# A change to a kernel

A Trainium2 kernel in Tile. Each change is traced through the code before it is run; then its result is given, and at the end why.

## The inputs

From the reference program:

~~~python
kernel_name = 'mk_seq_preln_d1_jaxref_r4_3f6865'
~~~

The reference program's inputs, by name, type and shape:

~~~text
L0_attn_x: float32 [8, 1024, 256]
L0_attn_Wq: float32 [256, 256]
L0_attn_bq: float32 [256]
L0_attn_Wk: float32 [256, 256]
L0_attn_bk: float32 [256]
L0_attn_Wv: float32 [256, 256]
L0_attn_bv: float32 [256]
L0_attn_Wo: float32 [256, 256]
L0_attn_bo: float32 [256]
L0_attn_dp_w1: float32 [256, 128]
L0_attn_dp_b1: float32 [128]
L0_attn_ln_g: float32 [128]
L0_attn_ln_b: float32 [128]
L0_attn_dp_w2: float32 [128, 1]
L0_attn_dp_b2: float32 [1]
L0_attn_g_w1: float32 [1, 16]
L0_attn_g_b1: float32 [16]
L0_attn_g_w2: float32 [16, 1]
L0_attn_g_b2: float32 [1]
L0_ffn_gate_w: float32 [8, 256]
L0_ffn_gate_bias: float32 [8]
L0_ffn_w1: float32 [8, 128, 256]
L0_ffn_w2: float32 [8, 256, 128]
L0_ffn_w3: float32 [8, 128, 256]
L0_ffn_shared_gate_w: float32 [256, 256]
L0_ffn_shared_up_w: float32 [256, 256]
L0_ffn_shared_down_w: float32 [256, 256]
~~~

## The kernel

This version passes the check below. Parts that the changes do not touch are left out, as marked.

~~~python
from collections import deque
from contextlib import ExitStack
import concourse.bass as bass
import concourse.tile as tile
from concourse import mybir
from concourse._compat import with_exitstack
from concourse.masks import make_identity
F32 = mybir.dt.float32
F32R = mybir.dt.float32r
BF16 = mybir.dt.bfloat16
I32 = mybir.dt.int32
AF = mybir.ActivationFunctionType
ALU = mybir.AluOpType
AX = mybir.AxisListType
# ... lines 15 to 21 stand in the diff
NG, HG, HP = 4, 4, 32
NT = S // P
KC = E // P
H1 = 128
GH = 16
NE, FF, SH = 8, 128, 256
# ... lines 28 to 39 stand in the diff
NP3 = 3
# ... lines 41 to 46 stand in the diff
for _n, _k in _VEC:
    VEC[_n] = (NVEC, NVEC + _k)
    NVEC += _k
@with_exitstack
def layer_kernel(ctx: ExitStack, tc: tile.TileContext, x, wqk, bqk, wvh, wo, vec,
                 gate_w, we, out):
    nc = tc.nc
    const = ctx.enter_context(tc.tile_pool(name="const", bufs=1))
    stat = ctx.enter_context(tc.tile_pool(name="stat", bufs=2))
    dram = ctx.enter_context(tc.tile_pool(name="dram", bufs=1, space=DRAM))
    ident = const.tile([P, P], F32, name="ident")
    make_identity(nc, ident)
    nhalf = const.tile([P, NT], F32, name="nhalf")
    nc.gpsimd.memset(nhalf, -0.5)
    before = const.tile([P, NE, NE], F32, name="before")
    nc.gpsimd.memset(before, 1.0)
    nc.gpsimd.affine_select(out=before, in_=before, pattern=[[1, NE], [-1, NE]],
                            compare_op=ALU.is_gt, fill=0.0, base=0, channel_multiplier=0)
    def rows(ap):
        return ap.rearrange("(c p) m -> p c m", p=P)
    def half(ap, m):
        b, hf = divmod(m, 2)
        return ap[b, hf * HB : (hf + 1) * HB, :].rearrange("(t p) e -> p t e", p=P)
    vec_sb = const.tile([P, NVEC], F32, name="vec_sb")
    nc.scalar.dma_start(vec_sb, vec.partition_broadcast(P))
    def par(name):
        a, z = VEC[name]
        return vec_sb[:, a:z]
    def moments(src, n, name, tag, pool):
        st = stat.tile([P, n, 6], F32, name=f"st_{name}", tag="st")
        mv = stat.tile([P, n, 2], F32, name=f"mv_{name}", tag="mv")
        for t in range(n):
            nc.vector.bn_stats(st[:, t, :], src[:, t, :])
        for t in range(n):
            nc.vector.bn_aggr(mv[:, t, :], st[:, t, :])
        ss = pool.tile([P, 2, n], F32, name=f"ss_{name}", tag=tag)
        nc.vector.tensor_scalar(ss[:, 0], mv[:, :, 1], EPS, None, ALU.add)
        nc.gpsimd.tensor_tensor(ss[:, 0], ss[:, 0], nhalf[:, :n], ALU.pow)
        nc.vector.scalar_tensor_tensor(ss[:, 1], mv[:, :, 0], -1.0, ss[:, 0], ALU.mult, ALU.mult)
        return ss
    def normed(dst, src, ss, t):
        nc.scalar.activation(dst, src, AF.Identity, bias=ss[:, 1, t : t + 1], scale=ss[:, 0, t : t + 1])
    def layer_norm(src, dst, n, name):
        ss = moments(src, n, name, "ss", stat)
        for t in range(n):
            normed(dst[:, t, :], src[:, t, :], ss, t)
    def three(ps, w, x, n=KC):
        k = 0
        for c in range(n):
            (wh, wl), (xh, xl) = w(c), x(c)
            for a, v in ((wh, xh), (wh, xl), (wl, xh)):
                nc.tensor.matmul(ps, lhsT=a, rhs=v, start=(k == 0), stop=(k == 3 * n - 1))
                k += 1
    def cut(ps, pool, shape, name, tag):
        hi = pool.tile(shape, F32R, name=f"{name}_h", tag=f"{tag}_h")
        lo = pool.tile(shape, F32R, name=f"{name}_l", tag=f"{tag}_l")
# ... lines 103 to 120 stand in the diff
    nc.gpsimd.memset(maskw, 0.0)
    nc.gpsimd.affine_select(out=maskw, in_=maskw, pattern=[[-1, HB]], compare_op=ALU.is_ge,
                            fill=MASKED, base=HB - P, channel_multiplier=1)
    def split_weights(src, n, m, name):
        raw = exq.tile([P, n, m], F32, name=f"raw_{name}", tag="ex")
        nc.scalar.dma_start(raw, src)
        hi = acon.tile([P, n, m], F32R, name=f"hi_{name}")
        lo = acon.tile([P, n, m], F32R, name=f"lo_{name}")
        nc.scalar.copy(hi, raw)
        nc.gpsimd.tensor_tensor(lo, raw, hi.bitcast(F32), ALU.subtract)
        return hi, lo
    wqk_s = split_weights(rows(wqk), KC, 2 * E, "wqk")
    bqk_sb = acon.tile([P, 4], F32, name="bqk_sb")
    nc.scalar.dma_start(bqk_sb, bqk)
# ... lines 135 to 169 stand in the diff
    for q, k in zip(qst, kst):
        nc.vector.memset(q[KQ:], 0.0)
        nc.gpsimd.memset(k[KQ:], 1.0)
    vs = [acon.tile([P, NT, NH, DH + 1], F32, name=f"v{n}") for n in range(2)]
    for v in vs:
# ... lines 175 to 181 stand in the diff
        dr = stat.tile([P, NT], F32, name=f"dr_{b}", tag="dr")
        for hf in range(2):
            xb = one.tile([P, 4, E], F32, name=f"x_{b}_{hf}", tag="x")
            nc.sync.dma_start(xb, half(x, 2 * b + hf))
            yield
            layer_norm(xb, xb, 4, f"x{b}_{hf}")
            yield
            xh = one.tile([P, KC, HB], F32R, name=f"xh_{b}_{hf}", tag="xh")
            xl = one.tile([P, KC, HB], F32R, name=f"xl_{b}_{hf}", tag="xl")
            for c in range(KC):
                pt = ps_ms.tile([P, HB], F32, name=f"pt_{b}_{hf}_{c}", tag="ms")
                for t in range(4):
                    nc.tensor.transpose(pt[:, t * P : (t + 1) * P], xb[:, t, c * P : (c + 1) * P], ident)
                nc.scalar.copy(xh[:, c, :], pt)
                nc.vector.tensor_tensor(xl[:, c, :], pt, xh[:, c, :].bitcast(F32), ALU.subtract)
                yield
            for j in (2, 0, 3, 1):
                col = slice(j * P, (j + 1) * P)
                pp = ps_ms.tile([P, HB], F32, name=f"pp_{b}_{hf}_{j}", tag="ms")
                three(pp, lambda c: (wqk_s[0][:, c, col], wqk_s[1][:, c, col]),
                      lambda c: (xh[:, c, :], xl[:, c, :]), KC)
                pr = two.tile([P, NP3, HB], BF16, name=f"pr_{b}_{hf}_{j}", tag="pr")
                rest = one.tile([P, HB], F32, name=f"rest_{b}_{hf}_{j}", tag="rest")
                bias = bqk_sb[:, j : j + 1]
                nc.scalar.activation(pr[:, 0, :], pp, AF.Identity, bias=bias)
                nc.vector.scalar_tensor_tensor(rest, pp, bias, pr[:, 0, :], ALU.add, ALU.subtract)
                nc.scalar.copy(pr[:, 1, :], rest)
                nc.gpsimd.tensor_tensor(pr[:, 2, :], rest, pr[:, 1, :], ALU.subtract)
# ... lines 210 to 215 left out
                pv = ps_ms.tile([P, E + H1], F32, name=f"pv_{b}_{n}", tag="ms")
# ... lines 217 to 223 left out
            def wide(name):
# ... lines 225 to 234 left out
        def small(name):
            return par(name).unsqueeze(1).broadcast_to([P, NT, GH])
# ... lines 237 to 243 left out
        nc.scalar.activation(gate, gate, AF.Tanh, bias=par("g_b2"))
# ... lines 245 to 252 left out
    def load(b, g):
        qs, ks = stacks(b, g)
        r = slice((g % 2) * HG * DH, (g % 2 + 1) * HG * DH)
        for dst, part, j in ((ks, KPART, 2 + g // 2), (qs, QPART, g // 2)):
            src = parts_of[b][j][r].rearrange("(i d) k s -> d k i s", d=DH)
            for n, k in enumerate(part):
                nc.scalar.dma_start(dst[n * DH : (n + 1) * DH], src[:, k])
    def maxima(b, g):
# ... lines 261 to 263 left out
        for t in range(NT):
# ... lines 265 to 274 left out
            for i in range(HG):
# ... lines 276 to 280 left out
                if (t % 4, i) == (3, HG - 1):
                    hf = t // 4
                    shift(b, g, hf, mx[:, :, 4 * hf : 4 * hf + 4], m2[:, :, 4 * hf : 4 * hf + 4])
                yield
    def shift(b, g, hf, mx, m2):
        qs, _ = stacks(b, g)
# ... lines 287 to 295 left out
        pt = ps_ms.tile([P, P], BF16, name=f"mt_{b}_{g}_{hf}", tag="ms")
# ... lines 297 to 302 left out
    def exponentials(b, g, qh, t, nxt):
# ... lines 304 to 306 left out
        ex = exq.tile([P, HG, HB], F32, name=f"ex_{b}_{g}_{qh}_{t}", tag="ex")
        for i in range(HG):
            sc = ps_ex.tile([P, HB], F32, name=f"sk_{b}_{g}_{qh}_{t}_{i}", tag="ex")
# ... lines 310 to 313 left out
        if c0 == t * P:
            nc.gpsimd.affine_select(out=ex[:, :, :P], in_=ex[:, :, :P], pattern=[[0, HG], [1, P]],
                                    compare_op=ALU.is_ge, fill=0.0, base=0, channel_multiplier=-1)
# ... lines 317 to 322 left out
    def normalise(b, g, qh):
# ... lines 324 to 326 left out
        if g == 0:
            o_of[b, qh] = one.tile([P, 4, NH, DH], F32, name=f"o_{b}_{qh}", tag=f"o{qh}")
        o = o_of[b, qh]
        pn = ps_ms.tile([P, 4, HG, HP], F32, name=f"pn_{b}_{g}_{qh}", tag="ms")
        for t in range(4):
            nc.tensor.transpose(pn[:, t], avs[:, t * P : (t + 1) * P], ident)
        rec = two.tile([P, 4, HG, 1], F32, name=f"rec_{b}_{g}_{qh}", tag="rec")
        nc.vector.reciprocal(rec, pn[:, :, :, 0:1])
        for t in range(4):
            nc.vector.tensor_tensor(o[:, t, g * HG : (g + 1) * HG, :], pn[:, t, :, 1 : DH + 1],
                                    rec[:, t].broadcast_to([P, HG, DH]), ALU.mult)
        yield
    def project(b):
        ss_of[b] = []
        for hf in range(2):
            xr = one.tile([P, 4, E], F32, name=f"xr_{b}_{hf}", tag="xr")
            nc.sync.dma_start(xr, half(x, 2 * b + hf))
            nc.gpsimd.tensor_tensor(xr, xr, par("bo").unsqueeze(1).broadcast_to([P, 4, E]), ALU.add)
            oT = one.tile([P, KC, HB], F32, name=f"oT_{b}_{hf}", tag="oT")
            o = o_of[b, hf].rearrange("p t h d -> p t (h d)")
            for c in range(KC):
                pt = ps_ms.tile([P, HB], F32, name=f"po_{b}_{hf}_{c}", tag="ms")
                for t in range(4):
                    nc.tensor.transpose(pt[:, t * P : (t + 1) * P], o[:, t, c * P : (c + 1) * P], ident)
                nc.scalar.copy(oT[:, c, :], pt)
            yield
            for t2 in range(2):
                po = ps_ms.tile([P, 2, E], F32, name=f"pw_{b}_{hf}_{t2}", tag="ms")
                for t in range(2):
                    tok = slice((2 * t2 + t) * P, (2 * t2 + t + 1) * P)
                    for c in range(KC):
                        nc.tensor.matmul(po[:, t, :], lhsT=oT[:, c, tok], rhs=wo_sb[:, c, :],
                                         start=(c == 0), stop=(c == KC - 1))
# ... lines 360 to 574 stand in the diff
    class Background:
        def __init__(self):
            self.queue = deque()
            self.pending = 0.0
        def add(self, gen, rate, first=False):
            (self.queue.appendleft if first else self.queue.append)((gen, rate))
        def step(self):
            if not self.queue:
                self.pending = 0.0
                return
            self.pending += self.queue[0][1]
            while self.pending >= 1 and self.queue:
                self.pending -= 1
                self.piece()
        def piece(self):
            try:
                next(self.queue[0][0])
            except StopIteration:
                self.queue.popleft()
# ... lines 594 to 600 stand in the diff
    load(0, 0)
    load(0, 1)
    run(maxima(0, 0))
# ... lines 604 to 609 stand in the diff
            qh, t, ex = late.popleft()
            weigh(b, g, qh, t, ex)
            if t == ORDER[qh][-1]:
                gen = normalise(b, g, qh)
                next(gen)
                near.add(gen, 1, True)
        for n, (qh, t) in enumerate(STEPS):
            late.append((qh, t, exponentials(b, g, qh, t, nxt)))
            if len(late) > LAG:
# ... lines 619 to 625 stand in the diff
                load(*units[k + 2])
        while late:
            weigh_next()
        run(nxt)
# ... lines 630 to 636 stand in the diff
    from concourse.bass_utils import run_bass_kernel_spmd
    def attn(name):
        return np.asarray(inputs["L0_attn_" + name])
    def ffn(name):
        return np.asarray(inputs["L0_ffn_" + name])
    vec = {k: (ffn(k) if k == "gate_bias" else attn(k)).reshape(-1) for k, _ in _VEC}
    w1, w3 = (np.concatenate([ffn(r), ffn("shared_" + s).reshape(-1, FF, E)]) for r, s in (("w1", "gate_w"), ("w3", "up_w")))
    w2 = np.concatenate([ffn("w2"), ffn("shared_down_w").reshape(E, -1, FF).transpose(1, 0, 2)])
    w13 = np.concatenate([w1.transpose(0, 2, 1), w3.transpose(0, 2, 1)], axis=2)
    arrays = {
        "x": attn("x"),
        "wqk": np.concatenate([attn("Wq"), attn("Wk")], axis=1),
        "bqk": np.concatenate([attn("bq"), attn("bk")]).reshape(4, P).T,
        "wvh": np.concatenate([attn("Wv"), attn("dp_w1")], axis=1),
        "wo": attn("Wo"),
        "vec": np.concatenate([vec[k] for k, _ in _VEC]),
        "gate_w": ffn("gate_w").T,
        "we": np.concatenate([w13.reshape(NX, KC, P, 2 * FF).transpose(0, 2, 1, 3).reshape(NX, P, KC * 2 * FF),
                              w2.transpose(0, 2, 1)], axis=2),
# ... lines 656 to 658 left out
    for name, a in arrays.items():
        a = np.ascontiguousarray(a)
        feed[f"in_{name}"] = a
        args.append(nc.dram_tensor(f"in_{name}", a.shape, mybir.dt.from_np(a.dtype), kind="ExternalInput").ap())
    args.append(nc.dram_tensor("out", (B, S, E), F32, kind="ExternalOutput").ap())
# ... lines 664 to 667 left out
~~~

## The check

Each version is built for the chip and then run in the instruction-level simulator with its race detector on. The run must end, and the outputs must be finite and agree with the reference within bounds. A version can fail by a data race, a semaphore race, a deadlock, NaN or inf, wrong values, a read of memory that it has not written, or a refusal by the build. The simulator fills memory that was never written with NaN and refuses most reads of bytes that still belong to an earlier tile. Tile gives a tile its slot at its first write; tiles of one tag take their slots in the order in which the code first writes them, while other ready work may be reordered; a deadlock over slots is found when the kernel is built. The race detector takes semaphore waits and drains, with what follows from them, as order. Queue order serves between TensorE's matmuls and transposes, except in the row-tile case below; on another engine it does not order a compute instruction's write after an earlier compute instruction's read, whatever the distance. It also counts as data races, when nothing orders them, two engines on one PSUM bank and 32-partition quadrant, reads included; two matmuls from different row tiles of one tiling mode into one bank and quadrant; and two Pool instructions in which different Q7 cores both read or both write the same 16 partitions, the cores being counted from each operand's start partition. A wait on an engine's compute instruction covers its earlier compute instructions. Most reads of SBUF or PSUM bytes last written under another tensor's name are refused, padding included.

## Change 1, to the kernel above

~~~diff
--- before.py
+++ after.py
@@ -15,7 +15,6 @@
 PSUM = bass.MemoryType.PSUM
 DRAM = bass.MemoryType.DRAM
 P = 128
-LOG_P = 7
 HB = 512
 B, S, E = 8, 1024, 256
 NH, DH = 16, 16
@@ -28,12 +27,13 @@
 EPS = 1e-5
 DATA = mybir.DependencyInfo(mybir.DependencyClass.Sync, mybir.DependencyReason.DATA)
 NX = NE + SH // FF
-SETTLE = 10
+GROUPS = ((0, 1, 2, 3), (4, 5), (6, 7))
+LOG_BS = 8
+BS = 1 << LOG_BS
+LOADS = 4
 LAG = 2
 PROLOGUE_RATE = 1.0
-FFN_RATE = 2.5
 WE = KC * 2 * FF + E
-NBLK = ((2 * S + NE * (P - 1)) // P + 1) // 2 * 2
 ORDER = ((0, 1, 2, 3), (4, 0, 5, 1, 6, 2, 7, 3))
 MASKED = -1e30
 LOWEST = -3e38
@@ -41,6 +41,8 @@
 QPART = (0, 0, 0, 1, 1, 2)
 KPART = (0, 1, 2, 0, 1, 0)
 KQ = len(QPART) * DH
+def nblk(g):
+    return (2 * S * len(GROUPS[g]) + NE * (BS - 1)) // BS
 _VEC = [("dp_b1", H1), ("ln_g", H1), ("ln_b", H1), ("dp_w2", H1), ("g_w1", GH), ("g_b1", GH),
         ("g_w2", GH), ("bo", E), ("bv", E), ("gate_bias", NE), ("dp_b2", 1), ("g_b2", 1)]
 VEC, NVEC = {}, 0
@@ -103,18 +105,20 @@
         nc.scalar.copy(hi, ps)
         nc.vector.tensor_tensor(lo, ps, hi.bitcast(F32), ALU.subtract)
         return hi, lo
-    acon = ctx.enter_context(tc.tile_pool(name="acon", bufs=1))
-    two = ctx.enter_context(tc.tile_pool(name="two", bufs=2))
-    exq = ctx.enter_context(tc.tile_pool(name="exq", bufs=3))
-    one = ctx.enter_context(tc.tile_pool(name="one", bufs=1))
-    fw = ctx.enter_context(tc.tile_pool(name="fw", bufs=2))
-    fx = ctx.enter_context(tc.tile_pool(name="fx", bufs=1))
-    fwt = ctx.enter_context(tc.tile_pool(name="fwt", bufs=3))
-    adr = ctx.enter_context(tc.tile_pool(name="adr", bufs=2, space=DRAM))
-    ps_ex = ctx.enter_context(tc.tile_pool(name="ps_ex", bufs=2, space=PSUM))
-    ps_mx = ctx.enter_context(tc.tile_pool(name="ps_mx", bufs=3, space=PSUM))
-    ps_av = ctx.enter_context(tc.tile_pool(name="ps_av", bufs=1, space=PSUM))
-    ps_ms = ctx.enter_context(tc.tile_pool(name="ps_ms", bufs=2, space=PSUM))
+    x1s = [dram.tile([NT, P, E], F32, name=f"x1_{b}") for b in range(B)]
+    xn_d = [dram.tile([nblk(g) * BS, E], F32, name=f"xn_d{g}") for g in range(len(GROUPS))]
+    y_d = [dram.tile([nblk(g) * BS, E], F32, name=f"y_d{g}") for g in range(len(GROUPS))]
+    ss_of = {}
+    att = ExitStack()
+    acon = att.enter_context(tc.tile_pool(name="acon", bufs=1))
+    two = att.enter_context(tc.tile_pool(name="two", bufs=2))
+    exq = att.enter_context(tc.tile_pool(name="exq", bufs=3))
+    one = att.enter_context(tc.tile_pool(name="one", bufs=1))
+    adr = att.enter_context(tc.tile_pool(name="adr", bufs=2, space=DRAM))
+    ps_ex = att.enter_context(tc.tile_pool(name="ps_ex", bufs=2, space=PSUM))
+    ps_mx = att.enter_context(tc.tile_pool(name="ps_mx", bufs=3, space=PSUM))
+    ps_av = att.enter_context(tc.tile_pool(name="ps_av", bufs=1, space=PSUM))
+    ps_ms = att.enter_context(tc.tile_pool(name="ps_ms", bufs=2, space=PSUM))
     ident_b = acon.tile([P, P], BF16, name="ident_b")
     make_identity(nc, ident_b)
     maskw = acon.tile([P, HB], BF16, name="maskw")
@@ -135,35 +139,6 @@
     wvh_s = split_weights(rows(wvh), KC, E + H1, "wvh")
     wo_sb = acon.tile([P, KC, E], F32, name="wo_sb")
     nc.scalar.dma_start(wo_sb, rows(wo))
-    gw_s = split_weights(rows(gate_w), KC, NE, "gw")
-    wtab = dram.tile([NX * P, 2, WE], F32, name="wtab")
-    for e in range(NX):
-        raw = exq.tile([P, WE], F32, name=f"raw_e{e}", tag="ex")
-        nc.scalar.dma_start(raw, we[e])
-        nc.gpsimd.tensor_scalar(raw[:, KC * 2 * FF :], raw[:, KC * 2 * FF :], 0.5, None, ALU.mult)
-        wt = fwt.tile([P, 2, WE], F32R, name=f"wt_e{e}", tag="wt")
-        nc.scalar.copy(wt[:, 0], raw)
-        nc.gpsimd.tensor_tensor(wt[:, 1], raw, wt[:, 0].bitcast(F32), ALU.subtract)
-        nc.scalar.dma_start(wtab[e * P : (e + 1) * P], wt.bitcast(F32))
-    earlier = acon.tile([P, P], BF16, name="earlier")
-    nc.gpsimd.memset(earlier, 1.0)
-    nc.gpsimd.affine_select(out=earlier, in_=earlier, pattern=[[1, P]], compare_op=ALU.is_gt, fill=0.0,
-                            base=0, channel_multiplier=-1)
-    ones = acon.tile([P, P], BF16, name="ones")
-    nc.gpsimd.memset(ones, 1.0)
-    starts = acon.tile([1, NBLK], F32, name="starts")
-    for j in range(NBLK):
-        nc.gpsimd.memset(starts[:, j : j + 1], float(j * P))
-    x1s = [dram.tile([NT, P, E], F32, name=f"x1_{b}") for b in range(B)]
-    xn_s = [dram.tile([NT, P, E], F32, name=f"xn_{b}") for b in range(B)]
-    xn_d = [dram.tile([NBLK * P, E], F32, name=f"xn_d{n}") for n in range(2)]
-    y_d = [dram.tile([NBLK * P, E], F32, name=f"y_d{n}") for n in range(2)]
-    zero = exq.tile([P, HG * HB], F32, name="zero", tag="ex")
-    nc.gpsimd.memset(zero, 0.0)
-    for d in xn_d:
-        for j in range(0, NBLK, 8):
-            n = min(8, NBLK - j)
-            nc.scalar.dma_start(d[j * P : (j + n) * P].rearrange("(p j) e -> p (j e)", p=P), zero[:, : n * E])
     NS = 3
     qst = [acon.tile([P, HG, S], BF16, name=f"qst{n}") for n in range(NS)]
     kst = [acon.tile([P, HG, S], BF16, name=f"kst{n}") for n in range(NS)]
@@ -175,7 +150,7 @@
         nc.gpsimd.memset(v[:, :, :, 0:1], 1.0)
     av = ps_av.tile([P, HB], F32, name="av")
     nc.vector.memset(av, 0.0)
-    parts_of, o_of, ss_of = {}, {}, {}
+    parts_of, o_of = {}, {}
     def prologue(b):
         parts_of[b] = [adr.tile([P, NP3, S], BF16, name=f"pd_{b}_{j}", tag=f"pd{j}") for j in range(4)]
         v = vs[b % 2]
@@ -360,215 +335,8 @@
                 nc.vector.tensor_tensor(xr[:, 2 * t2 : 2 * t2 + 2, :], xr[:, 2 * t2 : 2 * t2 + 2, :], po, ALU.add)
                 yield
             nc.sync.dma_start(x1s[b][4 * hf : 4 * hf + 4].rearrange("t p e -> p t e"), xr)
-            ss_of[b].append(moments(xr, 4, f"y{b}_{hf}", f"ssy{hf}", fw))
-            yield
-        ffn.add(shared(b), FFN_RATE)
-    def pair(tag, name):
-        return fw.tile([P, 2, E], F32, name=f"{tag}_{name}", tag=tag)
-    def turned(src, n, name, tag):
-        pt = ps_ms.tile([P, n, P], F32, name=f"pt_{name}", tag="ms")
-        for c in range(n):
-            nc.tensor.transpose(pt[:, c, :], src[:, c * P : (c + 1) * P], ident)
-        return cut(pt, fx if tag == "xt" else fw, [P, n, P], name, tag)
-    def hidden(xts, wts, name):
-        pg = ps_ms.tile([P, 2, 2, FF], F32, name=f"pg_{name}", tag="ms")
-        for k, (xt, wt) in enumerate(zip(xts, wts)):
-            w13 = wt[:, :, : KC * 2 * FF].rearrange("p k (c m) -> p k c m", c=KC)
-            three(pg[:, k], lambda c: (xt[0][:, c], xt[1][:, c]), lambda c: (w13[:, 0, c], w13[:, 1, c]))
-        th = fw.tile([P, 2, FF], F32, name=f"th_{name}", tag="th")
-        nc.scalar.activation(th, pg[:, :, 0], AF.Tanh, scale=0.5)
-        hd = fw.tile([P, 2, FF], F32, name=f"hd_{name}", tag="hd")
-        nc.vector.scalar_tensor_tensor(hd, th, 1.0, pg[:, :, 0], ALU.add, ALU.mult)
-        nc.vector.tensor_tensor(hd, hd, pg[:, :, 1], ALU.mult)
-        yield
-        return turned(hd.rearrange("p k m -> p (k m)"), 2, f"h{name}", "ht")
-    def expert(at, name):
-        wt = fwt.tile([P, 2, WE], F32R, name=f"wt_{name}", tag="wt")
-        nc.sync.dma_start(wt.bitcast(F32), wtab[at])
-        return wt
-    def chunked(xt, k):
-        return tuple(part[:, KC * k : KC * (k + 1)] for part in xt)
-    def two_tiles(ap, n):
-        return ap[n : n + 2].rearrange("t p e -> p t e")
-    def shared(b):
-        sig = fw.tile([P, NT, NE], F32, name=f"sig_{b}", tag="sig")
-        wts = [expert(slice((NE + k) * P, (NE + k + 1) * P), f"s{b}_{k}") for k in range(NX - NE)]
-        for n in range(0, NT, 2):
-            name = f"s{b}_{n}"
-            xr = pair("xr", name)
-            nc.sync.dma_start(xr, two_tiles(x1s[b], n))
-            yield
-            xn = pair("xn", name)
-            for t in range(2):
-                normed(xn[:, t], xr[:, t], ss_of[b][n // 4], n % 4 + t)
-            xt = turned(xn.rearrange("p t e -> p (t e)"), 2 * KC, f"x{name}", "xt")
-            yield
-            nc.sync.dma_start(two_tiles(xn_s[b], n), xn)
-            pl = ps_ms.tile([P, 2, NE], F32, name=f"pl_{name}", tag="ms")
-            for t in range(2):
-                three(pl[:, t], lambda c: (xt[0][:, KC * t + c], xt[1][:, KC * t + c]), lambda c: (gw_s[0][:, c], gw_s[1][:, c]))
-            nc.scalar.activation(sig[:, n : n + 2, :], pl, AF.Exp, scale=-1.0)
-            yield
-            hts = []
-            for t in range(2):
-                hts.append((yield from hidden([chunked(xt, t)] * 2, wts, f"{name}_{t}")))
-                yield
-            py = ps_ms.tile([P, 2, E], F32, name=f"py_{name}", tag="ms")
-            for t in range(2):
-                three(py[:, t], lambda c: (hts[t][0][:, c], hts[t][1][:, c]),
-                      lambda c: (wts[c][:, 0, KC * 2 * FF :], wts[c][:, 1, KC * 2 * FF :]), NX - NE)
-            nc.vector.tensor_tensor(xr, xr, py, ALU.add)
-            yield
-            nc.sync.dma_start(two_tiles(x1s[b], n), xr)
-        yield from routed(b, sig)
-    def top2(val, n, name):
-        full = [P, NT, n, n]
-        other, own = val.unsqueeze(2).broadcast_to(full), val.unsqueeze(3).broadcast_to(full)
-        ahead = one.tile(full, BF16, name=f"ahead_{name}", tag=f"ahead{n}")
-        equal = one.tile(full, BF16, name=f"equal_{name}", tag=f"equal{n}")
-        nc.vector.tensor_tensor(ahead, other, own, ALU.is_gt)
-        nc.vector.tensor_tensor(equal, other, own, ALU.is_equal)
-        nc.vector.tensor_tensor(equal, equal, before[:, :n, :n].unsqueeze(1).broadcast_to(full), ALU.mult)
-        nc.vector.tensor_tensor(ahead, ahead, equal, ALU.add)
-        rank = one.tile([P, NT, n], F32, name=f"rank_{name}", tag=f"rank{n}")
-        nc.vector.tensor_reduce(rank, ahead, AX.X, ALU.add)
-        nc.vector.tensor_scalar(rank, rank, 2.0, None, ALU.is_lt)
-        return rank
-    def running(src, shape, axis, name):
-        sh = 1
-        while sh < shape[axis]:
-            dst = one.tile(shape, F32, name=f"run_{name}_{sh}", tag=f"run{axis}_{sh}")
-            at = lambda a, z: tuple(slice(a, z) if k == axis else slice(None) for k in range(len(shape)))
-            nc.vector.tensor_copy(dst[at(0, sh)], src[at(0, sh)])
-            nc.vector.tensor_tensor(dst[at(sh, None)], src[at(sh, None)], src[at(0, shape[axis] - sh)], ALU.add)
-            src, sh = dst, 2 * sh
-        return src
-    def routed(b, s):
-        sh3 = [P, NT, NE]
-        def small(tag, shape=sh3, dtype=F32):
-            return one.tile(shape, dtype, name=f"{tag}_{b}", tag=f"r_{tag}")
-        nc.vector.tensor_scalar(s, s, 1.0, None, ALU.add)
-        nc.vector.reciprocal(s, s)
-        sc = small("sc")
-        nc.vector.tensor_tensor(sc, s, par("gate_bias").unsqueeze(1).broadcast_to(sh3), ALU.add)
-        duo = sc.rearrange("p t (g k) -> p t g k", k=2)
-        grp = small("grp", [P, NT, NE // 2])
-        nc.vector.tensor_tensor(grp, duo[:, :, :, 0], duo[:, :, :, 1], ALU.add)
-        gsel = top2(grp, NE // 2, f"g{b}")
-        yield
-        nc.vector.tensor_tensor(duo, duo, gsel.unsqueeze(3).broadcast_to([P, NT, NE // 2, 2]), ALU.mult)
-        sel = top2(sc, NE, f"e{b}")
-        yield
-        ew = small("ew")
-        nc.vector.tensor_tensor(ew, s, sel, ALU.mult)
-        den = small("den", [P, NT])
-        nc.vector.tensor_reduce(den, ew, AX.X, ALU.add)
-        nc.vector.tensor_scalar(den, den, 1e-20, None, ALU.add)
-        nc.vector.reciprocal(den, den)
-        nc.vector.tensor_tensor(ew, ew, den.unsqueeze(2).broadcast_to(sh3), ALU.mult)
-        nc.vector.tensor_scalar(ew, ew, 2.5, None, ALU.mult)
-        selb = small("selb", dtype=BF16)
-        nc.vector.tensor_copy(selb, sel)
-        pc = ps_ms.tile([P, 2, NT, NE], F32, name=f"pc_{b}", tag="ms")
-        nc.tensor.matmul(pc[:, 0], lhsT=earlier, rhs=selb, start=True, stop=True)
-        nc.tensor.matmul(pc[:, 1], lhsT=ones, rhs=selb, start=True, stop=True)
-        cnt = small("cnt")
-        nc.vector.tensor_copy(cnt, pc[:, 1])
-        slot = small("slot")
-        nc.vector.tensor_tensor(slot, pc[:, 0], cnt, ALU.subtract)
-        yield
-        total = running(cnt, sh3, 1, f"t{b}")
-        nc.vector.tensor_tensor(slot, slot, total, ALU.add)
-        pad = small("pad", [P, NE])
-        whole = small("whole", [P, NE], I32)
-        nc.vector.tensor_scalar(whole, total[:, NT - 1, :], P - 1.0, None, ALU.add)
-        nc.vector.tensor_scalar(whole, whole, LOG_P, LOG_P, ALU.arith_shift_right, ALU.arith_shift_left)
-        nc.vector.tensor_copy(pad, whole)
-        ends = running(pad, [P, NE], 1, f"e{b}")
-        nc.vector.tensor_tensor(pad, ends, pad, ALU.subtract)
-        nc.vector.tensor_tensor(slot, slot, pad.unsqueeze(1).broadcast_to(sh3), ALU.add)
-        nc.vector.scalar_tensor_tensor(slot, slot, 1.0, sel, ALU.add, ALU.mult)
-        at = small("at", [P, 2, NT])
-        nc.vector.tensor_reduce(at[:, 0], slot, AX.X, ALU.max)
-        nc.vector.tensor_reduce(at[:, 1], slot, AX.X, ALU.add)
-        nc.vector.tensor_tensor(at[:, 1], at[:, 1], at[:, 0], ALU.subtract)
-        yield
-        wt2 = fw.tile([P, 2, NT], F32, name=f"wt2_{b}", tag="wt2")
-        nc.vector.tensor_tensor(slot, slot, at[:, 0].unsqueeze(2).broadcast_to(sh3), ALU.is_equal)
-        nc.vector.tensor_tensor(slot, slot, ew, ALU.mult)
-        nc.vector.tensor_reduce(wt2[:, 0], slot, AX.X, ALU.add)
-        nc.vector.tensor_tensor(ew, ew, slot, ALU.subtract)
-        nc.vector.tensor_reduce(wt2[:, 1], ew, AX.X, ALU.add)
-        ix = fw.tile([P, 2, NT], I32, name=f"ix_{b}", tag="ix")
-        nc.vector.tensor_scalar(ix, at, 1.0, None, ALU.subtract)
-        past = small("past", [1, NBLK, NE])
-        nc.vector.tensor_tensor(past, starts.unsqueeze(2).broadcast_to([1, NBLK, NE]),
-                                ends[0:1].unsqueeze(1).broadcast_to([1, NBLK, NE]), ALU.is_ge)
-        be = small("be", [1, NBLK])
-        nc.vector.tensor_reduce(be, past, AX.X, ALU.add)
-        bi = fw.tile([1, NBLK], I32, name=f"bi_{b}", tag="bi")
-        nc.vector.tensor_scalar(bi, be, NE - 1.0, float(P), ALU.min, ALU.mult)
-        yield
-        xd, yd = xn_d[b % 2], y_d[b % 2]
-        scattered = []
-        for n in range(0, NT, 2):
-            xn = pair("xn", f"t{b}_{n}")
-            nc.sync.dma_start(xn, two_tiles(xn_s[b], n))
-            yield
-            for t in range(2):
-                for k in range(2):
-                    to = bass.IndirectOffsetOnAxis(ap=ix[:, k, n + t : n + t + 1], axis=0)
-                    ins = nc.gpsimd.indirect_dma_start(out=xd, out_offset=to, in_=xn[:, t], in_offset=None).ins
-                    for other in scattered:
-                        tc.declare_no_dep(ins, other, reason="slots differ")
-                    scattered.append(ins)
-                yield
-        for _ in range(SETTLE):
-            yield
-        def fetch(j):
-            wts = []
-            for n in range(j, j + 2):
-                at_row = nc.sync.value_load(bi[0:1, n : n + 1], min_val=0, max_val=(NE - 1) * P)
-                wts.append(expert(bass.ds(at_row, P), f"r{b}_{n}"))
-            xg = pair("xn", f"r{b}_{j}")
-            ins = nc.sync.dma_start(xg, xd[j * P : (j + 2) * P].rearrange("(t p) e -> p t e", p=P)).ins
-            for other in scattered[:-1]:
-                tc.add_manual_dep(ins, other.name, DATA, reason="reads what it scattered")
-            return wts, xg
-        ready = fetch(0)
-        for j in range(0, NBLK, 2):
-            name = f"r{b}_{j}"
-            wts, xg = ready
-            xt = turned(xg.rearrange("p t e -> p (t e)"), 2 * KC, f"x{name}", "xt")
-            yield
-            ht = yield from hidden([chunked(xt, k) for k in range(2)], wts, name)
-            yield
-            py = ps_ms.tile([P, 2, E], F32, name=f"py_{name}", tag="ms")
-            for k, wt in enumerate(wts):
-                three(py[:, k], lambda c: (ht[0][:, k], ht[1][:, k]),
-                      lambda c: (wt[:, 0, KC * 2 * FF :], wt[:, 1, KC * 2 * FF :]), 1)
-            yb = pair("yb", name)
-            nc.scalar.copy(yb, py)
-            if j + 2 < NBLK:
-                ready = fetch(j + 2)
-            yield
-            nc.sync.dma_start(yd[j * P : (j + 2) * P].rearrange("(t p) e -> p t e", p=P), yb)
-        for _ in range(SETTLE):
-            yield
-        for n in range(0, NT, 2):
-            acc = pair("xr", f"a{b}_{n}")
-            nc.sync.dma_start(acc, two_tiles(x1s[b], n))
-            for t in range(2):
-                yg = pair("yb", f"g{b}_{n}_{t}")
-                for k in range(2):
-                    at_slot = bass.IndirectOffsetOnAxis(ap=ix[:, k, n + t : n + t + 1], axis=0)
-                    nc.gpsimd.indirect_dma_start(out=yg[:, k], out_offset=None, in_=yd, in_offset=at_slot)
-                yield
-                for k in range(2):
-                    nc.vector.scalar_tensor_tensor(acc[:, t], yg[:, k], wt2[:, k, n + t : n + t + 1], acc[:, t],
-                                                   ALU.mult, ALU.add)
-            yield
-            nc.sync.dma_start(out[b, n * P : (n + 2) * P, :].rearrange("(t p) e -> p t e", p=P), acc)
+            ss_of[b].append(moments(xr, 4, f"y{b}_{hf}", f"ssy{b}_{hf}", const))
+            yield
     def run(gen):
         for _ in gen:
             pass
@@ -594,7 +362,14 @@
         def finish(self):
             while self.queue:
                 self.piece()
-    near, far, ffn = Background(), Background(), Background()
+    zero = acon.tile([P, 8 * E], F32, name="zero")
+    nc.gpsimd.memset(zero, 0.0)
+    def clear(g):
+        for j in range(0, nblk(g) * BS, 8 * P):
+            n = min(8, nblk(g) * BS // P - j // P)
+            nc.sync.dma_start(xn_d[g][j : j + n * P].rearrange("(p j) e -> p (j e)", p=P), zero[:, : n * E])
+            yield
+    near, far = Background(), Background()
     STEPS = [(qh, t) for qh in range(2) for t in ORDER[qh]]
     units = [(b, g) for b in range(B) for g in range(NG)]
     run(prologue(0))
@@ -604,6 +379,8 @@
     for k, (b, g) in enumerate(units):
         if g == 0 and b + 1 < B:
             far.add(prologue(b + 1), PROLOGUE_RATE)
+        if g == 1 and b in range(1, 1 + len(GROUPS)):
+            far.add(clear(b - 1), PROLOGUE_RATE)
         nxt = maxima(*units[k + 1]) if k + 1 < len(units) else iter(())
         late = deque()
         def weigh_next():
@@ -619,7 +396,6 @@
                 weigh_next()
             near.step()
             far.step()
-            ffn.step()
             if n == 8 and k + 2 < len(units):
                 if g == 2:
                     far.finish()
@@ -630,7 +406,320 @@
         if g == NG - 1:
             near.add(project(b), 1)
     near.finish()
-    ffn.finish()
+    att.close()
+    ffn_ctx = ctx.enter_context(ExitStack())
+    fcon = ffn_ctx.enter_context(tc.tile_pool(name="fcon", bufs=1))
+    grp = ffn_ctx.enter_context(tc.tile_pool(name="grp", bufs=len(GROUPS)))
+    rt = ffn_ctx.enter_context(tc.tile_pool(name="rt", bufs=1))
+    fx = ffn_ctx.enter_context(tc.tile_pool(name="fx", bufs=6))
+    fn = ffn_ctx.enter_context(tc.tile_pool(name="fn", bufs=22))
+    fw = ffn_ctx.enter_context(tc.tile_pool(name="fw", bufs=3))
+    ps_x = ffn_ctx.enter_context(tc.tile_pool(name="ps_x", bufs=2, space=PSUM))
+    ps_g = ffn_ctx.enter_context(tc.tile_pool(name="ps_g", bufs=2, space=PSUM))
+    ps_h = ffn_ctx.enter_context(tc.tile_pool(name="ps_h", bufs=2, space=PSUM))
+    ps_y = ffn_ctx.enter_context(tc.tile_pool(name="ps_y", bufs=2, space=PSUM))
+    earlier = fcon.tile([P, P], BF16, name="earlier")
+    nc.gpsimd.memset(earlier, 1.0)
+    nc.gpsimd.affine_select(out=earlier, in_=earlier, pattern=[[1, P]], compare_op=ALU.is_gt, fill=0.0,
+                            base=0, channel_multiplier=-1)
+    ones = fcon.tile([P, P], BF16, name="ones")
+    nc.gpsimd.memset(ones, 1.0)
+    most = max(nblk(g) for g in range(len(GROUPS)))
+    starts = fcon.tile([1, most], F32, name="starts")
+    for j in range(most):
+        nc.gpsimd.memset(starts[:, j : j + 1], float(j * BS))
+    w_hi = fcon.tile([P, 3, NX * E], F32R, name="w_hi")
+    w_lo = fcon.tile([P, 3, NX * E], F32R, name="w_lo")
+    def split(hi, lo, src, shape, name):
+        raw = fw.tile(shape, F32, name=f"raw_{name}", tag="raw")
+        nc.sync.dma_start(raw, src)
+        if name != "gw":
+            nc.gpsimd.tensor_scalar(raw[:, KC], raw[:, KC], 0.5, None, ALU.mult)
+        nc.scalar.copy(hi, raw)
+        nc.vector.tensor_tensor(lo, raw, hi.bitcast(F32), ALU.subtract)
+    gw = [fcon.tile([P, KC, NE], F32R, name=f"gw_{k}") for k in range(2)]
+    split(*gw, rows(gate_w), [P, KC, NE], "gw")
+    for e in (*range(NE, NX), *range(NE)):
+        col = slice(e * E, (e + 1) * E)
+        split(w_hi[:, :, col], w_lo[:, :, col], we[e].rearrange("p (c m) -> p c m", c=3), [P, 3, E], f"e{e}")
+    w_all = w_hi, w_lo
+    def pair(tag, name, pool=fw):
+        return pool.tile([P, 2, E], F32, name=f"{tag}_{name}", tag=tag)
+    def two_tiles(ap, n):
+        return ap[n : n + 2].rearrange("t p e -> p t e")
+    def turned(pool, src, n, name, tag):
+        pt = pool.tile([P, n, P], F32, name=f"pt_{name}", tag=tag)
+        for c in range(n):
+            nc.tensor.transpose(pt[:, c, :], src[:, c * P : (c + 1) * P], ident)
+        return cut(pt, fw, [P, n, P], name, tag)
+    def turn_x(xn, name):
+        return turned(ps_x, xn.rearrange("p t e -> p (t e)"), 2 * KC, f"x{name}", "xt")
+    def silu(pg, name):
+        th = fw.tile([P, 2, FF], F32, name=f"th_{name}", tag="th")
+        nc.scalar.activation(th, pg[:, :, 0], AF.Tanh, scale=0.5)
+        hd = fw.tile([P, 2, FF], F32, name=f"hd_{name}", tag="hd")
+        nc.vector.scalar_tensor_tensor(hd, th, 1.0, pg[:, :, 0], ALU.add, ALU.mult)
+        nc.vector.tensor_tensor(hd, hd, pg[:, :, 1], ALU.mult)
+        return hd
+    def turn_h(hd, name):
+        return turned(ps_h, hd.rearrange("p k m -> p (k m)"), 2, f"h{name}", "ht")
+    def at(parts, *ix):
+        return tuple(p[(slice(None), *ix)] for p in parts)
+    class Shared:
+        def __init__(self, g, b, n, xn, sig):
+            self.b, self.n, self.name, self.xn, self.sig = b, n, f"s{b}_{n}", xn, sig
+            self.xr = pair("xr", self.name)
+            nc.sync.dma_start(self.xr, two_tiles(x1s[b], n))
+        def first(self):
+            for t in range(2):
+                normed(self.xn[:, t], self.xr[:, t], ss_of[self.b][self.n // 4], self.n % 4 + t)
+            self.xt = turn_x(self.xn, self.name)
+        def second(self):
+            pl = ps_y.tile([P, 2, NE], F32, name=f"pl_{self.name}", tag="y")
+            for t in range(2):
+                three(pl[:, t], lambda c: at(self.xt, KC * t + c), lambda c: at(gw, c))
+            nc.scalar.activation(self.sig, pl, AF.Exp, scale=-1.0)
+            self.hd = []
+            for t in range(2):
+                name = f"{self.name}_{t}"
+                pg = ps_g.tile([P, 2, 2, FF], F32, name=f"pg_{name}", tag="g")
+                three(pg, lambda c: at(self.xt, KC * t + c),
+                      lambda c: at(w_all, c, slice(NE * E, None)))
+                self.hd.append(silu(pg, name))
+        def third(self):
+            self.ht = [turn_h(hd, f"{self.name}_{t}") for t, hd in enumerate(self.hd)]
+        def fourth(self):
+            py = ps_y.tile([P, 2, E], F32, name=f"py_{self.name}", tag="y")
+            for t in range(2):
+                three(py[:, t], lambda c: at(self.ht[t], c), lambda c: at(w_all, KC, slice((NE + c) * E, (NE + c + 1) * E)), NX - NE)
+            nc.vector.tensor_tensor(self.xr, self.xr, py, ALU.add)
+            nc.sync.dma_start(two_tiles(x1s[self.b], self.n), self.xr)
+    class Block:
+        def __init__(self, g, j, scattered, expert):
+            self.g, self.name, self.expert = g, f"r{g}_{j}", expert
+            self.span = slice(j * BS, (j + 1) * BS)
+            self.xg = pair("xg", self.name)
+            ins = nc.sync.dma_start(self.xg, self.slots(xn_d[g])).ins
+            for other in scattered[:-1]:
+                tc.add_manual_dep(ins, other.name, DATA, reason="reads what it scattered")
+        def slots(self, ap):
+            return ap[self.span].rearrange("(t p) e -> p t e", p=P)
+        def weights(self, c):
+            col = bass.ds(self.expert(), E)
+            return w_hi[:, c, col], w_lo[:, c, col]
+        def first(self):
+            self.xt = turn_x(self.xg, self.name)
+        def second(self):
+            pg = ps_g.tile([P, 2, 2, FF], F32, name=f"pg_{self.name}", tag="g")
+            for t in range(2):
+                three(pg[:, t], lambda c: at(self.xt, KC * t + c), lambda c: self.weights(c))
+            self.hd = silu(pg, self.name)
+        def third(self):
+            self.ht = turn_h(self.hd, self.name)
+        def fourth(self):
+            py = ps_y.tile([P, 2, E], F32, name=f"py_{self.name}", tag="y")
+            for t in range(2):
+                three(py[:, t], lambda c: at(self.ht, t), lambda c: self.weights(KC), 1)
+            yb = pair("yb", self.name)
+            nc.scalar.copy(yb, py)
+            nc.sync.dma_start(self.slots(y_d[self.g]), yb)
+    def top2(val, nt, n, name):
+        full = [P, nt, n, n]
+        other, own = val.unsqueeze(2).broadcast_to(full), val.unsqueeze(3).broadcast_to(full)
+        ahead = rt.tile(full, BF16, name=f"ahead_{name}", tag="ahead")
+        equal = rt.tile(full, BF16, name=f"equal_{name}", tag="equal")
+        nc.vector.tensor_tensor(ahead, other, own, ALU.is_gt)
+        yield
+        nc.vector.tensor_tensor(equal, other, own, ALU.is_equal)
+        yield
+        nc.vector.tensor_tensor(equal, equal, before[:, :n, :n].unsqueeze(1).broadcast_to(full), ALU.mult)
+        yield
+        nc.vector.tensor_tensor(ahead, ahead, equal, ALU.add)
+        yield
+        rank = rt.tile([P, nt, n], F32, name=f"rank_{name}", tag=f"rank{n}")
+        nc.vector.tensor_reduce(rank, ahead, AX.X, ALU.add)
+        nc.vector.tensor_scalar(rank, rank, 2.0, None, ALU.is_lt)
+        yield
+        return rank
+    def running(src, shape, axis, name):
+        sh = 1
+        while sh < shape[axis]:
+            dst = rt.tile(shape, F32, name=f"run_{name}_{sh}", tag=f"run{axis}{len(shape)}_{sh}")
+            part = lambda a, z: tuple(slice(a, z) if k == axis else slice(None) for k in range(len(shape)))
+            nc.vector.tensor_copy(dst[part(0, sh)], src[part(0, sh)])
+            nc.vector.tensor_tensor(dst[part(sh, None)], src[part(sh, None)], src[part(0, shape[axis] - sh)], ALU.add)
+            src, sh = dst, 2 * sh
+        return src
+    class Routing:
+        def __init__(self, g):
+            self.g, self.nt, self.nb = g, NT * len(GROUPS[g]), nblk(g)
+            self.sig = grp.tile([P, self.nt, NE], F32, name=f"sig_{g}", tag="sig")
+            self.xn, self.scattered, self.loaded, self.chosen = {}, [], {}, False
+        def choose(self):
+            g, nt, s = self.g, self.nt, self.sig
+            sh3 = [P, nt, NE]
+            def small(tag, shape=sh3, dtype=F32, pool=rt):
+                return pool.tile(shape, dtype, name=f"{tag}_{g}", tag=f"r_{tag}")
+            nc.vector.tensor_scalar(s, s, 1.0, None, ALU.add)
+            nc.vector.reciprocal(s, s)
+            yield
+            sc = small("sc")
+            nc.vector.tensor_tensor(sc, s, par("gate_bias").unsqueeze(1).broadcast_to(sh3), ALU.add)
+            duo = sc.rearrange("p t (g k) -> p t g k", k=2)
+            two_of = small("two", [P, nt, NE // 2])
+            nc.vector.tensor_tensor(two_of, duo[:, :, :, 0], duo[:, :, :, 1], ALU.add)
+            gsel = yield from top2(two_of, nt, NE // 2, f"g{g}")
+            nc.vector.tensor_tensor(duo, duo, gsel.unsqueeze(3).broadcast_to([P, nt, NE // 2, 2]), ALU.mult)
+            sel = yield from top2(sc, nt, NE, f"e{g}")
+            selb = small("selb", dtype=BF16)
+            nc.vector.tensor_copy(selb, sel)
+            pc = [ps_h.tile(sh3, F32, name=f"pc_{g}_{k}", tag="ht") for k in range(2)]
+            for p, w in zip(pc, (earlier, ones)):
+                nc.tensor.matmul(p, lhsT=w, rhs=selb, start=True, stop=True)
+            cnt, slot = small("cnt"), small("slot")
+            nc.vector.tensor_copy(cnt, pc[1])
+            nc.vector.tensor_tensor(slot, pc[0], cnt, ALU.subtract)
+            yield
+            total = running(cnt, sh3, 1, f"t{g}")
+            yield
+            nc.vector.tensor_tensor(slot, slot, total, ALU.add)
+            pad, whole = small("pad", [P, NE]), small("whole", [P, NE], I32)
+            nc.vector.tensor_scalar(whole, total[:, nt - 1, :], BS - 1.0, None, ALU.add)
+            nc.vector.tensor_scalar(whole, whole, LOG_BS, LOG_BS, ALU.arith_shift_right, ALU.arith_shift_left)
+            nc.vector.tensor_copy(pad, whole)
+            ends = running(pad, [P, NE], 1, f"e{g}")
+            nc.vector.tensor_tensor(pad, ends, pad, ALU.subtract)
+            nc.vector.tensor_tensor(slot, slot, pad.unsqueeze(1).broadcast_to(sh3), ALU.add)
+            nc.vector.scalar_tensor_tensor(slot, slot, 1.0, sel, ALU.add, ALU.mult)
+            both = small("both", [P, 2, nt])
+            nc.vector.tensor_reduce(both[:, 0], slot, AX.X, ALU.max)
+            nc.vector.tensor_reduce(both[:, 1], slot, AX.X, ALU.add)
+            nc.vector.tensor_tensor(both[:, 1], both[:, 1], both[:, 0], ALU.subtract)
+            self.ix = small("ix", [P, 2, nt], I32, grp)
+            nc.vector.tensor_scalar(self.ix, both, 1.0, None, ALU.subtract)
+            yield
+            for i in range(nt):
+                b, n = GROUPS[g][i // NT], i % NT
+                for k in range(2):
+                    ins = nc.gpsimd.indirect_dma_start(out=xn_d[g], out_offset=self.index(k, i),
+                                                       in_=self.xn[b, n // 2][:, n % 2], in_offset=None).ins
+                    for other in self.scattered:
+                        tc.declare_no_dep(ins, other, reason="slots differ")
+                    self.scattered.append(ins)
+            past = small("past", [1, self.nb, NE])
+            wide = [1, self.nb, NE]
+            nc.vector.tensor_tensor(past, starts[:, : self.nb].unsqueeze(2).broadcast_to(wide),
+                                    ends[0:1].unsqueeze(1).broadcast_to(wide), ALU.is_ge)
+            be = small("be", [1, self.nb])
+            nc.vector.tensor_reduce(be, past, AX.X, ALU.add)
+            self.bi = small("bi", [1, most], I32, grp)
+            nc.vector.tensor_scalar(self.bi[:, : self.nb], be, NE - 1.0, float(E), ALU.min, ALU.mult)
+            yield
+            ew, den = small("ew"), small("den", [P, nt])
+            nc.vector.tensor_tensor(ew, s, sel, ALU.mult)
+            nc.vector.tensor_reduce(den, ew, AX.X, ALU.add)
+            nc.vector.tensor_scalar(den, den, 1e-20, None, ALU.add)
+            nc.vector.reciprocal(den, den)
+            yield
+            nc.vector.tensor_tensor(ew, ew, den.unsqueeze(2).broadcast_to(sh3), ALU.mult)
+            nc.vector.tensor_scalar(ew, ew, 2.5, None, ALU.mult)
+            self.wt2 = small("wt2", [P, 2, nt], pool=grp)
+            nc.vector.tensor_tensor(slot, slot, both[:, 0].unsqueeze(2).broadcast_to(sh3), ALU.is_equal)
+            nc.vector.tensor_tensor(slot, slot, ew, ALU.mult)
+            nc.vector.tensor_reduce(self.wt2[:, 0], slot, AX.X, ALU.add)
+            nc.vector.tensor_tensor(ew, ew, slot, ALU.subtract)
+            nc.vector.tensor_reduce(self.wt2[:, 1], ew, AX.X, ALU.add)
+            self.chosen = True
+            yield
+        def index(self, k, i):
+            return bass.IndirectOffsetOnAxis(ap=self.ix[:, k, i : i + 1], axis=0)
+        def expert(self, j):
+            if j not in self.loaded:
+                n = min(LOADS, self.nb - j)
+                _, vals = nc.values_load_multi_w_load_instructions(
+                    self.bi[0:1, j : j + n], engines=(mybir.EngineType.PE,), min_val=0, max_val=(NE - 1) * E,
+                    skip_runtime_bounds_check_because="at most the last expert's, by the minimum taken above")
+                self.loaded.update(zip(range(j, j + n), vals))
+            return self.loaded[j]
+        def combine(self):
+            g, held = self.g, deque()
+            def add():
+                i, acc, ygs = held.popleft()
+                b, n = GROUPS[g][i // NT], i % NT
+                for t, yg in enumerate(ygs):
+                    for k in range(2):
+                        nc.vector.scalar_tensor_tensor(acc[:, t], yg[:, k], self.wt2[:, k, i + t : i + t + 1], acc[:, t],
+                                                       ALU.mult, ALU.add)
+                nc.sync.dma_start(out[b, n * P : (n + 2) * P, :].rearrange("(t p) e -> p t e", p=P), acc)
+            for i in range(0, self.nt, 2):
+                acc = pair("acc", f"a{g}_{i}")
+                nc.sync.dma_start(acc, two_tiles(x1s[GROUPS[g][i // NT]], i % NT))
+                ygs = []
+                for t in range(2):
+                    yg = pair("yg", f"g{g}_{i}_{t}", fx)
+                    for k in range(2):
+                        nc.gpsimd.indirect_dma_start(out=yg[:, k], out_offset=None, in_=y_d[g],
+                                                     in_offset=self.index(k, i + t))
+                    ygs.append(yg)
+                    yield
+                held.append((i, acc, ygs))
+                if len(held) > 1:
+                    add()
+                    yield
+            while held:
+                add()
+                yield
+    back = deque()
+    pipe = deque()
+    FETCH = 2
+    def behind():
+        while back:
+            try:
+                next(back[0])
+                return
+            except StopIteration:
+                back.popleft()
+    def advance():
+        for item in list(pipe):
+            if item[1]:
+                item[1].popleft()()
+        while pipe and not pipe[0][1]:
+            pipe.popleft()
+    def push(item):
+        pipe.append((item, deque((item.first, item.second, item.third, item.fourth))))
+        advance()
+    routings = [Routing(g) for g in range(len(GROUPS))]
+    def shared_items(g):
+        r = routings[g]
+        for i in range(0, r.nt, 2):
+            b, n = GROUPS[g][i // NT], i % NT
+            xn = r.xn[b, n // 2] = pair("xn", f"n{b}_{n}", fn)
+            yield Shared(g, b, n, xn, r.sig[:, i : i + 2, :])
+    def block_items(g):
+        r = routings[g]
+        for j in range(r.nb):
+            yield Block(g, j, r.scattered, lambda j=j: r.expert(j))
+    def flush():
+        while pipe:
+            advance()
+            behind()
+    for g in range(len(GROUPS)):
+        for item in shared_items(g):
+            push(item)
+            for _ in range(4):
+                behind()
+        advance()
+        back.append(routings[g].choose())
+    for g in range(len(GROUPS)):
+        while not routings[g].chosen:
+            behind()
+        for item in block_items(g):
+            push(item)
+            behind()
+        flush()
+        back.append(routings[g].combine())
+    while back:
+        behind()
 def kernel(**inputs):
     import numpy as np
     import concourse.bacc as bacc
~~~

### Trace

**Step 1, inventory.**
- Constants: LOG_P, SETTLE, FFN_RATE and NBLK go. GROUPS, LOG_BS=8, BS=256, LOADS and nblk arrive.
- Pools: attention pools move to stack `att`; fw, fx and fwt leave it. xn_d and y_d become one DRAM pair per group.
- Setup: wtab, gw_s, starts and the zero fill are removed.
- `project`: ss goes to `const` under tags `ssy{b}_{hf}`. The old FFN generators vanish.
- Main loop: `clear(g)` joins `far`, with `zero` in acon.
- After `att.close()`: new pools, resident w_hi/w_lo, classes Shared, Block and Routing, and a four-stage pipe.

**Step 2, block counts.** `nblk(0)` = (8192+2040)//256 = 39; groups 1 and 2 give (4096+2040)//256 = 23. The sum of the eight rounded-up counts is at most (total + 8·255)/256, so every slot fits. The last `starts` entry is 38·256, exact in F32. Clearing group 0 runs j = 0, 1024, ..., 9216; the last trip has n = min(8, 78-72) = 6, so 768 rows against `zero[:, :1536]`. The 39·256 = 9984 rows are all covered.

**Step 3, is the clear finished before `att.close()`?** `clear(b - 1)` is added at g == 1 for b = 1, 2, 3, and `if g == 2: far.finish()` drains it in the next unit. `zero` is memset whole before the generators exist. Each argument is evaluated at the call, so there is no late binding.

**Step 4, PSUM.** The old pools (2+3+1+2 banks) close; the new ones take 4·2 = 8. Widths: pt [4,128] F32 is 2 KiB, pg 512 floats, py 512, pc 32·8 = 256 floats. Each fits one bank. In `Shared.second` one group covers all of pg with 512 moving columns, the permitted maximum. A flat rhs against a multi-dimensional out already occurs in the passing `pg[:, k]`, so that form is accepted. In `Block.second`, t=1 starts only after t=0's six matmuls. Its start clears bits but not data, which the Trainium skill's PSUM page allows between finished groups.

**Step 5, SBUF after the close, in bytes.**
- fw, per buffer: raw 3072, xr/xt_h/xt_l/xg/yb/acc 12288, th/hd/ht_h/ht_l 4096. That is 19456, times 3 = 58368.
- fn 22·2048 = 45056; fx 6·2048 = 12288.
- fcon 61440+256+256+160+128 = 62240.
- grp (1024+256+160+256)·3 = 5088.
- rt: ahead/equal 8192, ranks 1536, sc/two/selb/cnt/slot 4096, runs 5120+96, pad/whole 64, both 256, past 1248, be 160, ew 1024, den 128, giving 21920.
- const: 512+32+256+4352+16·32 = 5664. Visible stat: (96+32+32+32)·2 = 384.

The sum is 211008. With 224-16 = about 208 KiB usable (the Trainium skill's SBUF page), the limit is about 212,800, so about 1,800 remain. Stat tiles in left-out lines could use some of it; those lines are not shown. It fits on the printed lines, narrowly.

**Step 6, xn slots.** Group 0 holds 16 pairs, 22 exist. Does the 7th pair of group 1 wait on a scatter coded later? `choose(0)` yields once, ten times in two top2 calls, then three times before the scatters, so they appear at the 15th `next`. Four `behind()` calls follow each group-1 item, so the scatters are coded after item 4. The 7th pair comes later and its slot can be released. In group 2, tile 31 reuses tile 9's slot, already scattered.

**Step 7, xr slots.** The constructor issues `nc.sync.dma_start(self.xr, ...)` before `advance()`. At item 3, xr_0, xr_1 and xr_2 are live in three buffers, and the last use of xr_0, in its `fourth`, is coded after xr_3's load. Is this a cycle? `fourth` of item 0 reads ht, weights and xr_0 only, nothing that follows xr_3. Its PE work, add and store can be scheduled while xr_3 awaits a slot, since other ready work may be reordered. Strict code order on sync would hang, but Tile is not bound to it. The first-write order within xr is kept. This resolves as a stall.

**Step 8, other pipe tags.** In one advance, item k-3 runs fourth, k-2 third, k-1 second, k first. Two ht pairs are read by fourth before the next two are written; hd behaves likewise. xt has a single reader stage. The pc pair on tag "ht" is read by vector in the same piece. No cycle appears.

**Step 9, is sig complete when `choose` begins?** The last item had only `first` on push. The extra `advance()` runs its `second`, which writes the last slice by Exp. `choose` is appended afterwards.

**Step 10, routing arithmetic.** The in-tile exclusive prefix plus inclusive tile total minus cnt is unchanged, now over 32 tiles with shifts 1 to 16. The largest slot is below 9984, exact. `whole` adds 255 and shifts by 8. `bi` = min(count, 7)·256, at most 1792, and the slice ends at 2048 of 2560. Registers load `bi[0:1, j:j+n]` with n clipped: j=36 gives 3 entries, all written.

**Step 11, weights.** `we[e]` splits as c=0 and c=1, each w1|w3, and index 2 w2. `raw[:, KC]` is halved, matching (tanh+1)·g. The shared slice from NE·E is [w1|w3] for two experts, matching `pg[:, :, 0]`. All ten columns of w_hi and w_lo are written before use. Block uses one expert for both tiles, consistent with BS = 256.

**Step 12, DRAM order.** The first scatter waits for the clears, and later scatters follow on Pool's issuing queue, so that wait precedes them too. Block loads depend on `scattered[:-1]` explicitly and on the final writer by tracking. They are built only after `chosen`, so the list is complete. Combine follows `flush()`, so all y_d blocks and x1s updates precede its gathers in code and are tracked. Every y_d block is written. In combine, at most two acc and four yg are held, within 3 and 6.

**Step 13, att names.** Nothing after the close reads acon, one or two; ss_of lives in const under unique tags, and ident, before and vec_sb are in const.

**Step 14, weighing.** No certain fault was found. Remaining risks are the narrow SBUF margin, the oversubscribed xr tag, and the PE register loads. The riskiest new access is the block load of xn_d after 64 mutually unordered scatters, closed by `for other in scattered[:-1]: tc.add_manual_dep(...)`. The forecast is that the version passes.

Verdict before the run: it passes the check (chance of passing: 73 in 100).

### Result

The version passed the check.

## Why change 1 passed

A near version deadlocked:

~~~text
DeadlockException: Deadlock detected!
Tile acc_a0_6_23097 (needed by I-23098, InstDMACopy from kernel.py::644) is waiting for a slot of tag 'acc' of pool 'fw' (bufs=3); all of that tag's slots are held by acc_a0_0_22624, acc_a0_2_22742, acc_a0_4_22938.
[cut]
~~~

From that version to this one (the hunks that bear on the fault; 11 others are left out):

~~~diff
--- before.py
+++ after.py
@@ -401,8 +410,8 @@
     ffn_ctx = ctx.enter_context(ExitStack())
     fcon = ffn_ctx.enter_context(tc.tile_pool(name="fcon", bufs=1))
-    grp = ffn_ctx.enter_context(tc.tile_pool(name="grp", bufs=2))
+    grp = ffn_ctx.enter_context(tc.tile_pool(name="grp", bufs=len(GROUPS)))
     rt = ffn_ctx.enter_context(tc.tile_pool(name="rt", bufs=1))
     fx = ffn_ctx.enter_context(tc.tile_pool(name="fx", bufs=6))
-    fn = ffn_ctx.enter_context(tc.tile_pool(name="fn", bufs=20))
+    fn = ffn_ctx.enter_context(tc.tile_pool(name="fn", bufs=22))
     fw = ffn_ctx.enter_context(tc.tile_pool(name="fw", bufs=3))
     ps_x = ffn_ctx.enter_context(tc.tile_pool(name="ps_x", bufs=2, space=PSUM))
@@ -695,5 +707,6 @@
         for item in shared_items(g):
             push(item)
-            behind()
+            for _ in range(4):
+                behind()
         advance()
         back.append(routings[g].choose())
~~~

The tightest place is slot order between `xn`, the PSUM tag "ht" and routing. Group 0 holds 16 `xn` pairs until its scatters, which are in the 15th `next` of `choose(0)`; its `pc` tiles, on tag "ht", are in the 12th.

Here `for _ in range(4): behind()` codes `pc` after group 1's third item and the scatters after its fourth. With `bufs=22`, the first pair that needs a freed slot is the 23rd, group 1's seventh item, so it waits only on earlier code.

The near version had 20 slots and one `behind()` per item. Group 1's fifth item, the 21st pair, waits for a scatter; that scatter needs `pc`, not coded until group 2's fourth item; and `pc` must follow the fifth item's own "ht" tiles. That closes a cycle. In its `grp` pool with `bufs=2`, `sig` of group 2 waits on `sig` of group 0, which the 16th `next` still reads. `bufs=len(GROUPS)` removes that.

The message names only `acc_a0_6`, likely a downstream victim: `acc` loads need just `x1s` and can run ahead, then wait for gathers that need the blocked scatters. The deciding rule, same-tag first writes in code order, is the stated checker behaviour. The deadlock was found in the build, so nothing reached a chip.

The trace in hindsight. The forecast was right. Step 6 decided it: the 15th `next`, the fourth group-1 item, the seventh pair and 22 slots all recount. It did not follow the link from the scatters through `pc` to tag "ht", and step 8 closed that tag with "No cycle appears" without placing `pc` in the order. No step asked why `grp` has three buffers. Step 5 recounts to 211008 bytes, leaving about 1,800, with stat tiles in left-out lines unseen; the pass settles that doubt and those on `xr` and the PE register loads for the build and simulator.

To carry over. When a generator that frees slots is interleaved with a pipeline that takes them, place its releasing instructions and its own tiles of shared tags in code order, and check that the first tile beyond `bufs` comes after them.
